# A change to a kernel

A Trainium2 kernel in raw Bass. Each change is traced through the code before it is run; then its result is given, and at the end why.

## The inputs

From the reference program:

~~~python
kernel_name = 'mk_hybrid_d1_jaxref_r8_6d8276'
~~~

The reference program's inputs, by name, type and shape:

~~~text
L0_attn_a_x: float32 [4, 1024, 256]
L0_attn_a_W_rvk: float32 [768, 256]
L0_attn_a_W_out: float32 [256, 256]
L0_attn_a_time_decay: float32 [256]
L0_attn_a_time_first: float32 [256]
L0_attn_b_wq: float32 [256, 256]
L0_attn_b_bq: float32 [256]
L0_attn_b_wk: float32 [256, 256]
L0_attn_b_bk: float32 [256]
L0_attn_b_wv: float32 [256, 256]
L0_attn_b_bv: float32 [256]
L0_attn_b_wg: float32 [256, 256]
L0_attn_b_bg: float32 [256]
L0_attn_b_wo: float32 [256, 256]
L0_attn_b_bo: float32 [256]
L0_attn_b_gn_w: float32 [256]
L0_attn_b_gn_b: float32 [256]
L0_attn_b_gamma: float32 [16]
L0_ffn_router_w: float32 [256, 64]
L0_ffn_router_bias: float32 [64]
L0_ffn_wg: float32 [64, 256, 64]
L0_ffn_wu: float32 [64, 256, 64]
L0_ffn_wd: float32 [64, 64, 256]
L0_ffn_swg: float32 [2, 256, 256]
L0_ffn_swu: float32 [2, 256, 256]
L0_ffn_swd: float32 [2, 256, 256]
~~~

## The kernel

This version passes the check below. Parts that the changes do not touch are left out, as marked.

~~~python
from contextlib import ExitStack
import concourse.bass as bass
from concourse import mybir
P = 128
F32 = mybir.dt.float32
BF16 = mybir.dt.bfloat16
I32 = mybir.dt.int32
U32 = mybir.dt.uint32
ALU = mybir.AluOpType
ACT = mybir.ActivationFunctionType
AX_X = mybir.AxisListType.X
EPS = 1e-5
class Arena:
    def __init__(self, tensor, floats):
        self.tensor, self.floats, self.at = tensor, floats, 0
# ... lines 16 to 42 left out
class Chain:
    def __init__(self, engine, sem, per_turn=0, turn=0, before=0):
        self.engine, self.sem, self.n = engine, sem, 0
        self.base = per_turn * turn + before
# ... lines 47 to 49 left out
    def settled(self):
        self.engine.wait_ge(self.sem, self.base + self.n)
# ... lines 52 to 58 left out
def time_mix(nc, k, x, w_rvk, w_out, time_decay, time_first):
    B, T, C = x.shape
    TB = T // P
    CH = C // P
    N = 512
    BLK = N // P
    HALVES = B * T // N
# ... lines 66 to 69 left out
    arena = k.arena
    arena.at = 0
# ... lines 72 to 75 left out
    first = arena.take(CH)
# ... lines 77 to 80 left out
    moments = arena.take(HALVES, BLK, 2)
    rstd = arena.take(HALVES, BLK)
    offset = arena.take(HALVES, BLK)
    xn = arena.take(2, BLK, C)
    xnt = arena.take(2, CH, N)
# ... lines 86 to 100 left out
    def place(n):
        return n // (2 * CH), n // CH % 2, n % CH
    with ExitStack() as ctx:
        sem = Sems(nc, ctx, "mix")
        rkv = [[ctx.enter_context(nc.psum_tensor(f"mix_{g}{c}", [P, N], F32)) for g in "kvr"] for c in range(2)]
        banks = [ctx.enter_context(nc.psum_tensor(f"mix_{g}", [P, N], F32)) for g in ("tp", "op")]
# ... lines 107 to 129 left out
        def _(act):
# ... lines 131 to 138 left out
            def copy_transposes(g):
                for c in range(CH):
                    act.wait_ge(sem("tp_full"), CH * g + c + 1)
                    act.activation(xnt[:, g % 2, c, :], banks[c][:, :], ACT.Copy).then_inc(sem("tp_read"), 1)
# ... lines 143 to 172 left out
            def normalise(g):
# ... lines 174 to 176 left out
                for j in range(BLK):
                    act.activation(xn[:, g % 2, j, :], k.res[:, BLK * g + j, :], ACT.Identity,
                                   bias=offset[:, g, j:j + 1], scale=rstd[:, g, j:j + 1]).then_inc(sem("xn_ready"), 1)
# ... lines 180 to 195 left out
        def _(pe):
            pe.wait_ge(k.const_ready, k.CONSTS)
            def transposes(g):
                for c in range(CH):
                    if g:
                        pe.wait_ge(sem("tp_read"), CH * (g - 1) + c + 1)
                    if g >= 4:
                        pe.wait_ge(sem("op_read"), CH * (g - 4) + c + 1)
                    for j in range(BLK):
                        if c == 0:
                            pe.wait_ge(sem("xn_ready"), BLK * g + j + 1)
                        last = pe.transpose(banks[c][:, j * P:(j + 1) * P], xn[:, g % 2, j, c * P:(c + 1) * P], k.ident[:, :])
                    last.then_inc(sem("tp_full"), 1)
# ... lines 209 to 220 left out
            def output(g):
                pe.wait_ge(sem("y_ready"), CH * (g + 1))
                for i, bank in enumerate(banks):
                    pe.wait_ge(sem("tp_read"), CH * min(g + 3, HALVES - 1) + i + 1)
                    if g:
                        pe.wait_ge(sem("op_read"), CH * (g - 1) + i + 1)
                    for j in range(2):
                        at = (2 * i + j) * P
                        for half in range(CH):
                            last = pe.matmul(bank[:, j * C:(j + 1) * C], yt[:, g % 2, half, at:at + P], wout[:, half, :],
                                             start=half == 0, stop=half == CH - 1)
                    last.then_inc(sem("op_full"), 1)
# ... lines 233 to 245 left out
        def _(pool):
# ... lines 247 to 249 left out
            def power(g):
                pool.wait_ge(sem("var_ready"), g + 1)
                steps.link(pool.tensor_tensor(rstd[:, g], rstd[:, g], k.minus_half[:, 0:BLK], ALU.pow))
                pool.tensor_tensor(offset[:, g], offset[:, g], rstd[:, g], ALU.mult).then_inc(sem("rstd_ready"), 1)
# ... lines 254 to 261 left out
        def _(dve):
# ... lines 263 to 269 left out
            steps = Chain(dve, sem("steps"))
# ... lines 271 to 278 left out
            def statistics(g):
                dve.wait_ge(sem(f"x{g}"), 16)
                for j in range(BLK):
                    steps.step(dve.bn_stats(stats[:, g, j, :], k.res[:, BLK * g + j, :]))
                steps.settled()
                for j in range(BLK):
                    steps.step(dve.bn_aggr(moments[:, g, j, :], stats[:, g, j, :]))
                steps.settled()
                steps.step(dve.tensor_scalar(rstd[:, g], moments[:, g, :, 1], EPS, None, ALU.add))
                steps.link(dve.tensor_scalar(offset[:, g], moments[:, g, :, 0], -1.0, None, ALU.mult))
                dve.sem_inc(sem("var_ready"), 1)
# ... lines 290 to 306 left out
                dve.wait_ge(sem("steps"), steps.n - 1)
# ... lines 308 to 340 left out
class Slots:
    TAIL = 8
    NOWHERE = 32768
# ... lines 344 to 351 left out
class Choices:
    def __init__(self, k, sem, ring, transfers, first=0):
        self.k, self.sem, self.ring, self.transfers, self.first = k, sem, ring, transfers, first
        self.G, self.K = ring.shape[1], ring.shape[2]
# ... lines 356 to 358 left out
    def gather(self, pool, t, apart=False):
        self.free(pool, t)
        for i in range(self.K):
            before = self.K * (t - self.first) + i - 2
            if apart and before >= 0:
                turn, place = divmod(before // self.K, self.G)
                pool.wait_ge(self.sem(f"in{(self.first + place) % self.G}_{i % 2}"),
# ... lines 366 to 376 left out
    def add_part(self, dve, pair, turn, place, i):
        k = self.k
        for j in range(2):
            if i == 0:
                for parity in range(min(self.transfers, 2)):
                    transfers = self.transfers // 2 if self.transfers > 1 else 1
                    dve.wait_ge(self.sem(f"in{place + j}_{parity}"), 16 * transfers * turn + 16 * transfers)
# ... lines 384 to 389 left out
    def add_tile(self, dve, t, turn, place):
        k = self.k
        tile = one_tile(k.res, t)
        for i in range(self.K):
            if i == 0:
                for parity in range(2):
                    dve.wait_ge(self.sem(f"in{place}_{parity}"), 16 * (self.K // 2) * (turn + 1))
# ... lines 397 to 403 left out
def experts(nc, k, phase, turn, scatters, early, sum_tiles, router_w, router_bias, w_gu, w_d, sw_gu, sw_d, out=None, first=None):
    NT, D = k.res.shape[1], k.res.shape[2]
    E = router_w.shape[1]
    F = w_d.shape[1]
    K = 4
    KH = D // P
    BLK = 4
    N = BLK * P
    NB = NT // BLK
    SH = sw_d.shape[0] // P
    NX = k.slots.tiles
    slots = k.slots
# ... lines 416 to 418 left out
    W = x_slots.shape[1]
    arena = k.arena
    arena.at = 0
    TRING, LRING, HRING = 4, 3, SH + 2
    xn = arena.take(NT, W)
# ... lines 424 to 428 left out
    place = arena.take(BLK, E)
    newer = arena.take(BLK, E)
# ... lines 431 to 434 left out
    xnt = [arena.take(KH, N)]
    assert arena.at <= E * D
    wd = arena.take(E, D, at=0)
    arena.at = E * D
# ... lines 439 to 442 left out
    rstd = arena.take(NB, BLK)
    offset = arena.take(NB, BLK)
# ... lines 445 to 468 left out
    moments = arena.take(NB, BLK, 2)
    best = arena.take(BLK, 8)
    which = arena.take(BLK, 8).bitcast(U32)
# ... lines 472 to 476 left out
    arena.at = at_experts
# ... lines 478 to 491 left out
    elif out is None:
        assert arena.at <= arena.floats
    G = 8
    if sum_tiles:
        arena.at = 0
        chosen_y = arena.take(G, K, D)
        late_sgu = arena.take(KH, 2 * SH * P)
        late_sd = arena.take(SH, D)
        late_xn = arena.take(max(len(FFN_LATER), 1), BLK, D)
        late_xnt = arena.take(2, KH * N).rearrange("p r (h n) -> p r h n", n=N)
        GRING, LATE_HRING = 3, 2 * SH
        late_sg = arena.take(GRING, N)
        late_sht = arena.take(LATE_HRING, N)
        assert arena.at <= E * D + 2 * KH * E * F
# ... lines 506 to 513 stand in the diff
    LANDED = 16 * BLK * K
    WD_LOADS = NB + 2
    assert 1 <= FB < NB - AHEAD + 2
    with ExitStack() as ctx:
        sem = Sems(nc, ctx, phase)
# ... lines 519 to 523 left out
        ranks = narrow[3][:, :].rearrange("p (j e) -> p j e", e=E)
        gate_ps = [wide[i][:, 0, :] for i in range(2)]
        up_ps = [wide[i][:, 1, :] for i in range(2)]
# ... lines 527 to 533 stand in the diff
                sp.wait_ge(sem(f"landed{n}"), LANDED)
        handed = {"slots": sem("slots_handed"), "y": sem("y_handed")}
        def hand_over(engine, what):
# ... lines 537 to 540 left out
        def route_sync(sp):
# ... lines 542 to 549 left out
            for n in range(NB):
                if n == NB - 2:
# ... lines 552 to 555 left out
                    sp.dma_start(expert_row[0:1], slots.expert.rearrange("(o n) -> o n", o=1)).then_inc(sem("expert_in"), 16)
# ... lines 557 to 561 left out
                if n < NB - 1:
                    wait_landed(sp, n)
                    if n < DONE:
                        sp.wait_ge(sem("tp_full"), KH * (turn_of[n] + 1))
# ... lines 566 to 569 left out
        def route_tensor(pe):
            def transposes(n, h):
                pe.wait_ge(sem("xn_done"), BLK * (n + 1))
                if turn_of[n]:
                    pe.wait_ge(sem("tp_read"), KH * turn_of[n] + h)
                for j in range(BLK):
                    last = pe.transpose(tp_of(n, h)[:, j * P:(j + 1) * P], xn[:, BLK * n + j, h * P:(h + 1) * P],
                                        k.ident[:, :])
                last.then_inc(sem("tp_full"), 1)
            def logits(n):
                pe.wait_ge(sem("tp_read"), KH * (turn_of[n] + 1))
                if n:
                    pe.wait_ge(sem("lg_copied"), n)
                for j in range(BLK):
                    for h in range(KH):
                        last = pe.matmul(lg[:, j, :], xnt[n % TRING][:, h, j * P:(j + 1) * P], rw[:, h, :],
                                         start=h == 0, stop=h == KH - 1)
                last.then_inc(sem("lg_full"), 1)
            def rank(n):
                pe.wait_ge(sem("chosen_ready"), n + 1)
                if n:
                    pe.wait_ge(sem("ranks_read"), n)
                pe.matmul(ranks[:, 0:BLK, :], k.tri_bf[:, :], chosen[:, :], start=True, stop=False, skip_group_check=True)
                for back in range(1, BLK):
                    pe.matmul(ranks[:, back:BLK, :], k.ones_bf[:, :], chosen[:, 0:(BLK - back) * E],
                              start=False, stop=back == BLK - 1, skip_group_check=True)
                for j in range(BLK):
                    last = pe.matmul(ranks[:, BLK, :], k.ones_bf[:, :], chosen[:, j * E:(j + 1) * E],
                                     start=j == 0, stop=j == BLK - 1, skip_group_check=True)
                last.then_inc(sem("ranked"), 1)
            def gate_up(n, j):
                q = SH * n + j
                pe.wait_ge(sem("tp_read"), KH * (turn_of[n] + 1))
# ... lines 603 to 620 left out
            if first:
                pe.sem_inc(sem("lg_full"), DONE)
                pe.sem_inc(sem("ranked"), DONE)
# ... lines 624 to 669 left out
            pe.wait_ge(sem("tp_full"), KH * NB)
# ... lines 671 to 675 left out
        def route_scalar(act):
# ... lines 677 to 683 left out
            def keep_transposes(n, h):
                act.wait_ge(sem("tp_full"), KH * turn_of[n] + h + 1)
                if n >= TRING:
                    if n - TRING < FB:
                        act.wait_ge(sem("gu_full"), SH * (n - TRING + 1))
                    act.wait_ge(sem("lg_full"), n - TRING + 1)
                act.activation(xnt[n % TRING][:, h, :], tp_of(n, h)[:, :], ACT.Copy).then_inc(sem("tp_read"), 1)
            def keep_logits(n):
                act.wait_ge(sem("lg_biased"), n + 1)
                if n >= LRING:
                    act.wait_ge(sem("picks_done"), n - LRING + 1)
                act.activation(logit[n % LRING], lg[:, :, :], ACT.Copy).then_inc(sem("lg_copied"), 1)
# ... lines 696 to 701 left out
            if first:
                act.sem_inc(sem("xn_done"), BLK * DONE)
                act.sem_inc(sem("lg_copied"), DONE)
                normalise(2)
                for n in (2, 0, 1):
                    keep_transposes(n, 0)
# ... lines 708 to 713 stand in the diff
                normalise(0, 2)
                keep_transposes(0, 0)
                keep_transposes(0, 1)
                normalise(1)
                keep_logits(0)
                keep_transposes(1, 0)
                keep_transposes(1, 1)
                normalise(2)
                keep_transposes(2, 0)
                keep_transposes(2, 1)
                keep_logits(1)
                silu(0, 0)
                normalise(3)
                keep_logits(2)
# ... lines 728 to 748 left out
            act.wait_ge(sem("tp_read"), KH * NB)
# ... lines 750 to 752 left out
            hand_over(act, "slots")
        def route_gpsimd(pool):
            pool.iota(tile_no[0:NX // 2], [[P, 2]], base=0, channel_multiplier=2 * P,
                      allow_small_or_imprecise_dtypes=True).then_inc(sem("tables"), 1)
            powers = Chain(pool, sem("power_steps"))
            def power(first, end):
                pool.wait_ge(sem("var_ready"), end)
                powers.link(pool.tensor_tensor(rstd[:, first:end], rstd[:, first:end],
                                               k.minus_half[:, 0:BLK * (end - first)].rearrange("p (n j) -> p n j", j=BLK),
                                               ALU.pow))
                pool.tensor_tensor(offset[:, first:end], offset[:, first:end], rstd[:, first:end], ALU.mult)\
                    .then_inc(sem("moments_ready"), end - first)
            if scatters:
                pool.iota(xn[:, BLK * DONE:, D + K:D + 2 * K], [[K * P, NT - BLK * DONE], [1, K]],
                          base=K * P * BLK * DONE - slots.NOWHERE, channel_multiplier=K,
                          allow_small_or_imprecise_dtypes=True).then_inc(sem("tables"), 1)
            else:
# ... lines 770 to 788 stand in the diff
                                                out_offset=bass.IndirectOffsetOnAxis(ap=slot[:, t, i:i + 1], axis=0))\
                            .then_inc(sem(f"landed{n}"), 16)
                if n == DONE and first:
                    power(SEEN + 2, NB)
                if n == 1 and not first:
                    power(5, NB)
            pool.wait_ge(sem("moments_ready"), NB)
            hand_over(pool, "slots")
        def route_vector(dve):
            steps = Chain(dve, sem("steps"))
            def statistics(n):
                for j in range(BLK):
                    steps.step(dve.bn_stats(stats[:, j, :], k.res[:, BLK * n + j, :]))
                steps.settled()
                for j in range(BLK):
                    steps.step(dve.bn_aggr(moments[:, n, j], stats[:, j, :]))
                steps.settled()
                steps.step(dve.tensor_scalar(rstd[:, n], moments[:, n, :, 1], EPS, None, ALU.add))
                steps.link(dve.tensor_scalar(offset[:, n], moments[:, n, :, 0], -1.0, None, ALU.mult))
                dve.sem_inc(sem("var_ready"), 1)
# ... lines 809 to 837 left out
            def slots_of(n):
# ... lines 839 to 885 left out
            def pick_gates(n):
                by_choice = hot[n % LRING].rearrange("p (t i) e -> p t i e", i=K)
                dve.wait_ge(sem("lg_copied"), n + 1)
                steps.link(dve.tensor_tensor(picked.rearrange("p (t i) e -> p t i e", i=K), by_choice,
                                             logit[n % LRING].unsqueeze(2).to_broadcast([P, BLK, K, E]), ALU.mult))
                steps.link(dve.tensor_reduce(gate[:, BLK * n:BLK * (n + 1), :].rearrange("p t i -> p (t i)"), picked,
                                             AX_X, ALU.add))
                dve.sem_inc(sem("picks_done"), 1)
# ... lines 894 to 904 left out
            def name_pages():
# ... lines 906 to 908 left out
                dve.wait_ge(sem("tables"), 1)
# ... lines 910 to 915 left out
            if first:
                dve.sem_inc(sem("var_ready"), SEEN)
                dve.sem_inc(sem("lg_biased"), DONE)
                dve.sem_inc(sem("ranks_read"), DONE)
# ... lines 920 to 933 stand in the diff
                normalise_first(2)
                for n in range(2, 5):
                    statistics(n)
                choose(0)
                slots_of(0)
                statistics(5)
                choose(1)
                slots_of(1)
                multiply(0, 0)
                choose(2)
                pick_gates(0)
                multiply(0, 1)
                slots_of(2)
                pick_gates(1)
                statistics(6)
# ... lines 949 to 999 left out
        def experts_sync(sp):
# ... lines 1001 to 1009 left out
            sp.wait_ge(sem(f"landed{NB - 1}"), LANDED)
# ... lines 1011 to 1032 left out
            def transposes(n):
                pe.wait_ge(exp_sem(f"x_in{n % XRING}"), 16 * (n // XRING + 1))
                if n >= 2:
                    pe.wait_ge(exp_sem("xt_read"), n - 1)
                for j in range(2):
                    for h in range(KH):
                        last = pe.transpose(xt_ps[n % 2][:, (j * KH + h) * P:(j * KH + h + 1) * P],
                                            xin[:, n % XRING, j, h * P:(h + 1) * P], k.ident[:, :])
                last.then_inc(exp_sem("xt_full"), 1)
# ... lines 1042 to 1210 left out
        choices = Choices(k, sum_sem, chosen_y, 1) if sum_tiles else None
# ... lines 1212 to 1228 left out
        def sum_tensor(pe):
            def transposes(m, h):
                pe.wait_ge(sum_sem("xn_done"), m + 1)
                if m or h:
                    pe.wait_ge(sum_sem("tp_read"), KH * m + h)
                for j in range(BLK):
                    last = pe.transpose(tp[:, j * P:(j + 1) * P], late_xn[:, m, j, h * P:(h + 1) * P], k.ident[:, :])
                last.then_inc(sum_sem("tp_full"), 1)
            def gate_up(q):
                m, j = q // SH, q % SH
                pe.wait_ge(sum_sem("tp_read"), KH * (m + 1))
# ... lines 1240 to 1276 left out
        def sum_scalar(act):
# ... lines 1278 to 1285 left out
            def keep_transposes(m, h):
                act.wait_ge(sum_sem("tp_full"), KH * m + h + 1)
                if m >= 2:
                    act.wait_ge(sum_sem("gu_full"), SH * (m - 1))
                act.activation(late_xnt[:, m % 2, h, :], tp[:, :], ACT.Copy).then_inc(sum_sem("tp_read"), 1)
# ... lines 1291 to 1366 left out
        def _(dve):
            route_vector(dve)
            experts_vector(dve)
# ... lines 1370 to 1376 stand in the diff
        self.landed = k.first_landed
        self.D = k.res.shape[2]
        self.BLK, self.K, self.E = 4, k.gate.shape[2], experts
        BLK, K, E, R = self.BLK, self.K, self.E, self.ROUTED
        KH, NB = self.D // P, k.res.shape[1] // BLK
        W = self.D + k.slots.TAIL
        here = arena.at
        arena.at = arena.floats - (NB + 8) * E - 192
        self.TOP = arena.at
        self.ends = arena.take(NB, E)
        self.count = arena.take(2, E)
        self.rows = arena.take(2, E).bitcast(I32)
        self.place_of = arena.take(E)
# ... lines 1390 to 1406 stand in the diff
        self.chosen = [arena.take(BLK * E // 2).bitcast(BF16) for _ in range(R)]
        self.slot_f = arena.take(BLK * K)
        self.row = arena.take(BLK * K).bitcast(I32)
        self.within = arena.take(BLK * K).bitcast(I32)
        self.odd = arena.take(BLK * K).bitcast(I32)
        self.over = arena.take(E).bitcast(I32)
# ... lines 1413 to 1420 stand in the diff
        arena.at = here
    def load(self, sp):
# ... lines 1423 to 1425 left out
    def statistics(self, dve, steps, n):
        for j in range(self.BLK):
            steps.step(dve.bn_stats(self.stats[:, j, :], self.k.res[:, self.BLK * n + j, :]))
        steps.settled()
        for j in range(self.BLK):
            steps.step(dve.bn_aggr(self.moments[:, n, j], self.stats[:, j, :]))
        steps.settled()
        steps.step(dve.tensor_scalar(self.rstd[:, n], self.moments[:, n, :, 1], EPS, None, ALU.add))
        steps.link(dve.tensor_scalar(self.offset[:, n], self.moments[:, n, :, 0], -1.0, None, ALU.mult))
        dve.sem_inc(self.sem("first_var"), 1)
    def power(self, pool, powers, first, end):
        pool.wait_ge(self.sem("first_var"), end)
        here = self.rstd[:, first:end]
        powers.link(pool.tensor_tensor(here, here, self.k.minus_half[:, 0:self.BLK * (end - first)]
                                       .rearrange("p (n j) -> p n j", j=self.BLK), ALU.pow))
        pool.tensor_tensor(self.offset[:, first:end], self.offset[:, first:end], here, ALU.mult)\
            .then_inc(self.sem("first_rstd"), end - first)
    def normalise(self, act, t):
        n, j = t // self.BLK, t % self.BLK
        act.wait_ge(self.sem("first_rstd"), n + 1)
        act.activation(self.xn[:, t, 0:self.D], self.k.res[:, t, :], ACT.Identity, bias=self.offset[:, n, j:j + 1],
                       scale=self.rstd[:, n, j:j + 1]).then_inc(self.sem("first_xn"), 1)
# ... lines 1448 to 1455 stand in the diff
            last.then_inc(self.sem("first_tp"), 1)
    def keep_transposes(self, act, n, banks):
        for h, bank in enumerate(banks):
            act.wait_ge(self.sem("first_tp"), 2 * n + h + 1)
            act.activation(self.xnt[n][:, h, :], bank[:, :], ACT.Copy).then_inc(self.sem("first_xnt"), 1)
    def logits_of(self, bank, n):
        at = n * self.BLK * self.E
        return bank[:, at:at + self.BLK * self.E].rearrange("p (j e) -> p j e", e=self.E)
    def logits(self, pe, n, bank):
        pe.wait_ge(self.sem("first_w"), 32)
        pe.wait_ge(self.sem("first_xnt"), 2 * self.ROUTED)
        lg = self.logits_of(bank, n)
        for j in range(self.BLK):
            for h in range(2):
                last = pe.matmul(lg[:, j, :], self.xnt[n][:, h, j * P:(j + 1) * P], self.rw[:, h, :],
                                 start=h == 0, stop=h == 1)
        last.then_inc(self.sem("first_lg"), 1)
    def keep_logits(self, act, bank):
        act.wait_ge(self.sem("first_lg"), self.ROUTED)
        act.activation(self.logit.rearrange("p n j e -> p (n j e)"), bank[:, 0:self.ROUTED * self.BLK * self.E], ACT.Copy)\
            .then_inc(self.sem("first_logit"), 1)
    def choose(self, dve, steps, n):
        BLK, K, E = self.BLK, self.K, self.E
# ... lines 1479 to 1498 left out
    def rank(self, pe, n, bank):
        BLK, E = self.BLK, self.E
# ... lines 1501 to 1503 left out
        if n:
            pe.wait_ge(self.sem("first_read"), n)
# ... lines 1506 to 1513 left out
    def pick_gates(self, dve, steps, n):
        BLK, K, E = self.BLK, self.K, self.E
        steps.link(dve.tensor_tensor(self.picked.rearrange("p (t i) e -> p t i e", i=K),
                                     self.hot[n].rearrange("p (t i) e -> p t i e", i=K),
                                     self.logit[:, n].unsqueeze(2).to_broadcast([P, BLK, K, E]), ALU.mult))
        steps.link(dve.tensor_reduce(self.k.gate[:, BLK * n:BLK * (n + 1), :].rearrange("p t i -> p (t i)"), self.picked,
                                     AX_X, ALU.add))
    def places(self, dve, steps, n, bank):
        BLK, K, E = self.BLK, self.K, self.E
# ... lines 1523 to 1525 left out
        place, count, rows, ends, shift = self.place, self.count, self.rows, self.ends, self.shift
# ... lines 1527 to 1533 left out
        dve.sem_inc(self.sem("first_read"), 1)
# ... lines 1535 to 1549 left out
    def slots_of(self, dve, steps, n):
        BLK, K, E = self.BLK, self.K, self.E
        now = n % 2
        steps.link(dve.tensor_tensor(self.picked.rearrange("p (t i) e -> p t i e", i=K),
                                     self.hot[n].rearrange("p (t i) e -> p t i e", i=K),
                                     self.place.unsqueeze(2).to_broadcast([P, BLK, K, E]), ALU.mult))
# ... lines 1556 to 1562 left out
        dve.sem_inc(self.sem("first_slots"), 1)
# ... lines 1564 to 1566 left out
        steps.step(dve.tensor_tensor(self.place_of, self.count[:, now], self.shift, ALU.add))
        steps.link(dve.tensor_tensor(self.rows_of, self.rows[:, now], self.shift, ALU.add))
    def number_pairs(self, pool):
# ... lines 1570 to 1583 stand in the diff
def retention(nc, k, w_qk, w_vg, w_o, b_q, b_k, b_vg, b_o, gn_w, gn_b, gamma, sw_gu, sw_d, router_w, router_bias, batches):
    B = batches
    NT, D = k.res.shape[1], k.res.shape[2]
    TB = NT // B
    HEADS = gamma.shape[0]
    DH = D // HEADS
    CH = D // P
    HC = HEADS // CH
    GR = 4
    BLK = 4
    N = BLK * P
    T = TB * P
    H = TB // BLK
    COUNT = float(T * DH)
    assert DH * 2 * GR == P and H == 2 and CH == 2
    arena = k.arena
    arena.at = 0
    G = TB
# ... lines 1602 to 1616 left out
    moments = arena.take(BLK, 2)
    rstd = arena.take(BLK)
    offset = arena.take(BLK)
    xn = arena.take(TB, D)
    xnt = arena.take(H, CH, N)
# ... lines 1622 to 1631 left out
    update = arena.take(CH, P)
# ... lines 1633 to 1638 left out
    W = 3 * P + 1
# ... lines 1640 to 1649 left out
    first = FirstBlocks(k, router_w.shape[1], router_w, router_bias, masked_at + GR * 4 * P)
# ... lines 1651 to 1665 left out
    with ExitStack() as ctx:
        sem = Sems(nc, ctx, "ret")
        first.sem = sem
        choices = Choices(k, sem, chosen_y, k.gate.shape[2])
# ... lines 1670 to 1673 left out
        sc = [bank(f"sc{g}") for g in range(GR)]
# ... lines 1675 to 1685 left out
        PJ_T = 3 * CH
# ... lines 1687 to 1699 left out
        def _(sp):
# ... lines 1701 to 1732 left out
            sp.wait_ge(sem("added"), 2 * choices.K * (TB // 2 * (B - 1) + BLK // 2))
            first.load(sp)
        @block.tensor
        def _(pe):
# ... lines 1737 to 1790 left out
            def chunks(b):
                def output_of(j):
# ... lines 1793 to 1795 left out
                    pe.wait_ge(sem("masked_ready"), GR * (TB * b + j + 1))
# ... lines 1797 to 1813 left out
                for j in range(TB):
# ... lines 1815 to 1820 left out
                    for c in range(CH):
                        for g in range(GR):
                            if c == 0:
                                pe.wait_ge(sem("sc_read"), GR * (TB * b + j) + g + 1)
# ... lines 1825 to 1844 left out
            def output(b, last_one=False):
                for i in range(TB // 2):
                    pe.wait_ge(sem("rt_read"), RT_TURN * b + TB + 2 + max(i, 1))
                    if i == 0 and not last_one:
                        pe.wait_ge(sem("gated"), CH * (b + 1))
                    if i % (BLK // 2) == 0 and last_one:
                        pe.wait_ge(sem("gated"), CH * (b + 1 + i // (BLK // 2)))
                    for j in range(2):
                        for c in range(CH):
                            at = (2 * i + j) * P
                            last = pe.matmul(outs[i % 2][:, j * D:(j + 1) * D], ret[:, c, at:at + P], wo[:, c, :],
                                             start=c == 0, stop=c == CH - 1)
                    last.then_inc(sem("rt_full"), 1)
# ... lines 1858 to 1885 left out
            for g in range(GR):
                pe.matmul(sc[g][:, :], reverse, turned[:, g].rearrange("p c q n -> p (c q n)"), start=True, stop=True)\
                    .then_inc(sem("decay_turned"), 1)
            for b in range(B - 1):
                ending = b == B - 2
                chunks(b)
                transpose_x(b + 1, 0)
# ... lines 1893 to 1921 stand in the diff
        @block.scalar
        def _(act):
# ... lines 1924 to 1939 left out
            def normalise(b, h):
                act.wait_ge(sem("rstd_ready"), H * b + h + 1)
                for j in range(BLK):
                    act.activation(xn[:, BLK * h + j, :], one_tile(k.res, TB * b + BLK * h + j), ACT.Identity,
                                   bias=offset[:, j:j + 1], scale=rstd[:, j:j + 1]).then_inc(sem("xn_ready"), 1)
# ... lines 1945 to 1947 left out
            def copy_xt(b, h, first=False):
                act.wait_ge(sem("tp_full"), tp_project(b, h, first) + 1)
                act.activation(xnt[:, h, 0, :], tpx[0][:, :], ACT.Copy).then_inc(sem("tp_read"), 1)
                act.wait_ge(sem("tx_full"), H * b + h + 1)
                act.activation(xnt[:, h, 1, :], tpx[1][:, :], ACT.Copy).then_inc(sem("tx_read"), 1)
# ... lines 1953 to 1955 left out
            def add_bias(b, h, uses):
# ... lines 1957 to 1979 left out
            def chunks(b):
                for j in range(TB):
# ... lines 1982 to 1986 left out
                    if b == B - 2 and j >= TB // 2:
                        act.wait_ge(sem("added"), 2 * choices.K * (TB // 2 * (B - 1) + BLK // 2))
# ... lines 1989 to 2011 left out
            add_bias(0, 0, range(2 * CH))
            normalise(0, 1)
            act.wait_ge(sem("w_vg"), 16 * LOADS)
            add_bias(0, 0, range(2 * CH, PJ_T))
            copy_xt(0, 1, first=True)
            add_bias(0, 1, range(PJ_T))
            for g in range(GR):
                act.wait_ge(sem("decay_turned"), g + 1)
                act.activation(decay[:, g].rearrange("p c q n -> p (c q n)"), sc[g][:, :], ACT.Copy)\
                    .then_inc(sem("decay_ready"), 1)
            for b in range(B - 1):
                chunks(b)
# ... lines 2024 to 2034 stand in the diff
                copy_xt(b + 1, 1)
                add_bias(b + 1, 1, range(3))
                squares(b)
                add_bias(b + 1, 1, range(3, PJ_T))
            chunks(B - 1)
            squares(B - 1)
# ... lines 2041 to 2047 left out
        def _(pool):
            powers_made = Chain(pool, sem("power_steps"))
            def layernorm_power(n):
                pool.wait_ge(sem("var_ready"), n + 1)
                powers_made.link(pool.tensor_tensor(rstd, rstd, k.minus_half[:, 0:BLK], ALU.pow))
                pool.tensor_tensor(offset, offset, rstd, ALU.mult).then_inc(sem("rstd_ready"), 1)
# ... lines 2054 to 2075 left out
            def constants():
# ... lines 2077 to 2081 left out
                pool.affine_select(out=reverse, in_=reverse, compare_op=ALU.not_equal, fill=1.0, base=1 - P,
                                   pattern=[[1, P]], channel_multiplier=1).then_inc(sem("reverse"), 1)
                pool.wait_ge(sem("blocks"), 1)
                cells = blocks.rearrange("p (a b) -> p a b", b=DH)
                pool.affine_select(out=cells, in_=cells, compare_op=ALU.is_ge, fill=0.0, base=0,
                                   pattern=[[-DH, HC], [0, DH]], channel_multiplier=1).then_inc(sem("blocks"), 1)
                pool.wait_ge(sem("blocks"), 2)
                pool.affine_select(out=cells, in_=cells, compare_op=ALU.is_ge, fill=0.0, base=DH - 1,
                                   pattern=[[DH, HC], [0, DH]], channel_multiplier=-1).then_inc(sem("blocks"), 1)
# ... lines 2091 to 2112 left out
            for b in range(B - 1):
# ... lines 2114 to 2128 left out
                if more:
                    gather(b + 2, range(4, 6))
                if b == B - 3:
# ... lines 2132 to 2143 stand in the diff
            dve.sem_inc(sem("rt_read"), 1)
            dve.sem_inc(sem("up_read"), 1)
            dve.sem_inc(sem("pjv_read"), 2)
            def statistics(b, h):
                choices.settled(dve, TB // 2 * b + BLK // 2 * (h + 1))
# ... lines 2149 to 2155 left out
                for j in range(BLK):
                    steps.step(dve.bn_aggr(moments[:, j, :], stats[:, j, :]))
# ... lines 2158 to 2176 left out
            def keep_values(b, h):
                for m in range(PJ_T, PJ_USES):
                    dve.wait_ge(sem("pj_full"), pj_project(b, h) + m + 1)
                    for i in range(2):
                        t = BLK * h + 2 * (m - PJ_T) + i
                        place = values[:, t].rearrange("p g (s d) -> p g s d", d=DH)[:, :, 0:3:2, :]
# ... lines 2183 to 2185 left out
            def chunk(b, j):
# ... lines 2187 to 2189 left out
                for g in range(GR):
                    dve.wait_ge(sem("sc_full"), GR * (TB * b + j) + g + 1)
                    dve.tensor_tensor(masked[:, j % 2, g, :], sc[g][:, :], decay[:, g].rearrange("p c q n -> p (c q n)"),
                                      ALU.mult).then_inc(sem("sc_read"), 1)
                dve.wait_ge(sem("sc_read"), GR + GR * (TB * b + j + 1))
                dve.sem_inc(sem("masked_ready"), GR)
# ... lines 2196 to 2246 left out
            def output(b, pairs=range(TB // 2)):
                dve.wait_ge(sem("bias_added"), b + 1)
                for i in pairs:
                    dve.wait_ge(sem("rt_full"), RT_TURN * b + TB + 2 + i + 1)
                    tiles = k.res[:, bass.ds(TB * b + 2 * i, 2), :]
                    dve.tensor_tensor(tiles, tiles, outs[i % 2][:, :].rearrange("p (j d) -> p j d", d=D), ALU.add)\
                        .then_inc(sem("rt_read"), 1)
# ... lines 2254 to 2298 left out
            dve.wait_ge(sem("decay_ready"), GR)
            dve.sem_inc(sem("sc_read"), GR)
# ... lines 2301 to 2306 left out
            looking = Chain(dve, sem("first_steps"))
            for b in range(B - 1):
# ... lines 2309 to 2311 left out
                add_choices(b + 1, 3)
                if b == B - 2:
                    statistics(b + 1, 1)
# ... lines 2315 to 2330 stand in the diff
                    statistics(b + 1, 1)
                    if b == B - 3:
                        first.statistics(dve, looking, 0)
# ... lines 2334 to 2336 left out
                    if b == B - 3:
                        first.statistics(dve, looking, 1)
# ... lines 2339 to 2341 left out
                    output(b, range(2))
                    add_tile(b + 2, 3)
                    output(b, range(2, TB // 2))
                    statistics(b + 2, 0)
            chunks(B - 1)
# ... lines 2347 to 2356 stand in the diff
class Kept:
    CONSTS = 7
    def __init__(self, nc, ctx):
# ... lines 2360 to 2373 left out
        self.slots = Slots(nc, 32 * P, 256, 64, 4)
# ... lines 2375 to 2379 left out
        self.arena = Arena(sb("arena", [P, floats], F32), floats)
# ... lines 2381 to 2388 left out
    def make_constants(self, pool):
# ... lines 2390 to 2396 left out
        pool.iota(self.iota64[:, :], [[1, 64]], base=0, channel_multiplier=0,
                  allow_small_or_imprecise_dtypes=True).then_inc(made, 1)
        pool.wait_ge(made, self.CONSTS)
        pool.affine_select(out=self.ident[:, :], in_=self.ident[:, :], compare_op=ALU.not_equal, fill=1.0, base=0,
                           pattern=[[-1, P]], channel_multiplier=1).then_inc(self.const_ready, 1)
        pool.affine_select(out=self.tri_bf[:, :], in_=self.tri_bf[:, :], compare_op=ALU.is_gt, fill=0.0, base=0,
                           pattern=[[1, P]], channel_multiplier=-1).then_inc(self.const_ready, 1)
# ... lines 2404 to 2411 left out
        first = retention(nc, k, w_qk, w_vg, w_o, b_q, b_k, b_vg, b_o, gn_w, gn_b, gamma, sw_gu, sw_d, router_w, router_bias, x.shape[0])
# ... lines 2413 to 2419 left out
    D = g[a + "x"].shape[-1]
# ... lines 2421 to 2452 left out
~~~

## The check

Each version is built for the chip and then run in the instruction-level simulator with its race detector on. The run must end, and the outputs must be finite and agree with the reference within bounds. A version can fail by a data race, a semaphore race, a deadlock, NaN or inf, wrong values, a read of memory that it has not written, or a refusal by the build. The simulator fills memory that was never written with NaN and refuses most reads of bytes that still belong to an earlier tile.

## Change 1, to the kernel above

~~~diff
--- before.py
+++ after.py
@@ -506,8 +506,9 @@
     if first:
         ends, count, rows = first.ends, first.count, first.rows
         place_of, rows_of, shift = first.place_of, first.rows_of, first.shift
-    SEEN = first.BLOCKS if first else 0
+    SEEN = first.SEEN if first else 0
     DONE = first.ROUTED if first else 0
+    SENT = first.SENT if first else 0
     order = [DONE] + list(range(DONE)) + list(range(DONE + 1, NB))
     turn_of = {n: at for at, n in enumerate(order)}
     AHEAD = 3
@@ -527,7 +528,7 @@
         def tp_of(n, h):
             return narrow[1][:, :] if turn_of[n] == 0 and h else tp
         def wait_landed(sp, n):
-            if n < DONE:
+            if n < SENT:
                 for parity in range(2):
                     sp.wait_ge(first.landed[parity], LANDED // 2 * (n + 1))
             else:
@@ -708,6 +709,7 @@
                     keep_transposes(n, 1)
                 keep_logits(2)
                 silu(0, 0)
+                act.wait_ge(sem("first_picked"), 1)
                 normalise(3)
                 silu(0, 1)
             else:
@@ -770,19 +772,20 @@
                 pool.memset(xn[:, :, D:W], 0.0).then_inc(sem("tables"), 1)
             if first:
                 pool.sem_inc(sem("moments_ready"), SEEN)
-                power(SEEN, SEEN + 2)
             else:
                 power(0, 1)
                 power(1, 2)
                 power(2, 5)
             pool.wait_ge(k.slots_zeroed, 16 * k.ZEROINGS)
             pool.wait_ge(sem("tables"), 2)
-            for n in range(DONE, NB):
+            for n in range(SENT, NB):
                 pool.wait_ge(sem("xn_done"), BLK * (n + 1))
                 pool.wait_ge(sem("slots_ready"), n + 2 if n else 1)
                 for j in range(BLK):
                     if n == 0 and j == BLK // 2:
                         pool.wait_ge(sem("slots_ready"), 2)
+                    if first and n == SENT and j == BLK // 2:
+                        power(SEEN, SEEN + 2)
                     t = BLK * n + j
                     for i in range(K):
                         pool.indirect_dma_start(out=x_slots, in_=xn[:, t, :], in_offset=None,
@@ -920,14 +923,16 @@
                 dve.sem_inc(sem("chosen_ready"), DONE)
                 dve.sem_inc(sem("picks_done"), DONE)
                 dve.sem_inc(sem("slots_ready"), DONE + 1)
+                first.pick_gates(dve, steps, 1)
+                dve.sem_inc(sem("first_picked"), 1)
+                statistics(3)
                 statistics(4)
-                statistics(5)
                 choose(2)
                 multiply(0, 0)
                 slots_of(2)
                 multiply(0, 1)
-                statistics(6)
-                statistics(7)
+                for n in range(5, NB):
+                    statistics(n)
             else:
                 statistics(0)
                 statistics(1)
@@ -1370,7 +1375,7 @@
             if sum_tiles:
                 sum_vector(dve)
 class FirstBlocks:
-    BLOCKS, ROUTED = 4, 2
+    SEEN, ROUTED, SENT = 3, 2, 1
     def __init__(self, k, experts, router_w, router_bias, spare_at):
         arena, self.k, self.sem = k.arena, k, None
         self.router_w, self.router_bias = router_w, router_bias
@@ -1390,17 +1395,20 @@
         self.rows_of = arena.take(E)
         self.shift = arena.take(E)
         self.stats = arena.take(BLK, 6)
-        self.moments = arena.take(self.BLOCKS, BLK, 2)
-        self.rstd = arena.take(self.BLOCKS, BLK)
-        self.offset = arena.take(self.BLOCKS, BLK)
+        self.moments = arena.take(self.SEEN, BLK, 2)
+        self.rstd = arena.take(self.SEEN, BLK)
+        self.offset = arena.take(self.SEEN, BLK)
         arena.at = 0
         self.xn = arena.take(BLK * R, W)
+        self.xnt = [arena.take(KH, BLK * P), arena.take(KH, BLK * P, at=spare_at)]
         self.rw = arena.take(KH, E)
         self.bias = arena.take(E)
+        assert arena.at >= 3 * BLK * W
         self.logit = arena.take(R, BLK, E)
-        self.xnt = [arena.take(KH, BLK * P), arena.take(KH, BLK * P, at=spare_at)]
         self.EARLY_END = arena.at
         arena.at = 4 * K * self.D
+        self.place = arena.take(BLK, E)
+        self.newer = arena.take(BLK, E)
         self.biased = arena.take(BLK, E)
         self.best = arena.take(BLK, 8)
         self.which = arena.take(BLK, 8).bitcast(U32)
@@ -1413,8 +1421,7 @@
         self.fresh = arena.take(E)
         self.since = arena.take(E)
         self.moved = arena.take(E)
-        self.place = arena.take(BLK, E)
-        self.newer = arena.take(BLK, E)
+        arena.at = max(arena.at, 5 * BLK * W)
         self.picked = arena.take(BLK * K, E)
         self.hot = [arena.take(BLK * K * E // 2).bitcast(BF16).rearrange("p (t e) -> p t e", e=E) for _ in range(R)]
         assert arena.at <= 8 * K * self.D
@@ -1448,8 +1455,8 @@
     def transposes(self, pe, n, banks):
         pe.wait_ge(self.sem("first_xn"), self.BLK * (n + 1))
         for h, bank in enumerate(banks):
-            if n:
-                pe.wait_ge(self.sem("first_xnt"), 2 * (n - 1) + h + 1)
+            if n and h:
+                pe.wait_ge(self.sem("first_xnt"), 1)
             for j in range(self.BLK):
                 last = pe.transpose(bank[:, j * P:(j + 1) * P], self.xn[:, self.BLK * n + j, h * P:(h + 1) * P],
                                     self.k.ident[:, :])
@@ -1570,14 +1577,14 @@
         K, D = self.K, self.D
         pool.iota(self.xn[:, :, D + K:D + 2 * K], [[K * P, self.BLK * self.ROUTED], [1, K]], base=-self.k.slots.NOWHERE,
                   channel_multiplier=K, allow_small_or_imprecise_dtypes=True).then_inc(self.sem("first_numbers"), 1)
-    def scatter(self, pool, n, turns):
+    def scatter(self, pool):
         pool.wait_ge(self.sem("first_numbers"), 1)
-        pool.wait_ge(self.sem("first_xn"), self.BLK * (n + 1))
-        pool.wait_ge(self.sem("first_slots"), n + 1)
-        for at in turns:
-            t, i = self.BLK * n + at // self.K, at % self.K
-            if self.K * t + i >= 2:
-                pool.wait_ge(self.landed[at % 2], 16 * ((self.K * t + i) // 2))
+        pool.wait_ge(self.sem("first_xn"), self.BLK)
+        pool.wait_ge(self.sem("first_slots"), 1)
+        for at in range(self.BLK * self.K):
+            t, i = at // self.K, at % self.K
+            if at >= 2:
+                pool.wait_ge(self.landed[at % 2], 16 * (at // 2))
             pool.indirect_dma_start(out=self.k.slots.x, in_=self.xn[:, t, :], in_offset=None,
                                     out_offset=bass.IndirectOffsetOnAxis(ap=self.k.slot[:, t, i:i + 1], axis=0))\
                 .then_inc(self.landed[at % 2], 16)
@@ -1893,29 +1900,28 @@
                 if ending:
                     pe.wait_ge(sem("sc_read"), GR + GR * TB * (b + 1))
                     first.transposes(pe, 0, sc[1:3])
+                    first.transposes(pe, 1, sc[0:2])
                 pe.wait_ge(sem("rt_read"), RT_TURN * b + TB + 1)
                 pe.wait_ge(sem("up_read"), 1 + UP_TURN * (b + 1))
                 project(b + 1, 0, range(CH))
                 if ending:
-                    first.transposes(pe, 1, sc[1:3])
+                    first.logits(pe, 0, sc[2])
+                    first.logits(pe, 1, sc[2])
                 project(b + 1, 0, range(CH, 2 * CH))
-                if ending:
-                    first.logits(pe, 0, sc[1])
-                    first.logits(pe, 1, sc[1])
                 group_sum(b, 0)
                 project(b + 1, 0, range(2 * CH, PJ_USES))
                 if ending:
-                    first.rank(pe, 0, sc[2])
+                    first.rank(pe, 0, sc[1])
                 transpose_x(b + 1, 1)
                 project(b + 1, 1, range(5))
-                if ending:
-                    first.rank(pe, 1, sc[2])
                 group_sum(b, 1)
                 project(b + 1, 1, range(5, PJ_USES))
                 output(b)
             pe.wait_ge(sem("first_logit"), 1)
-            pe.wait_ge(sem("first_read"), 2)
+            pe.wait_ge(sem("first_read"), 1)
             chunks(B - 1)
+            pe.wait_ge(sem("sc_read"), GR + GR * TB * B)
+            first.rank(pe, 1, sc[1])
             group_sum(B - 1, 0)
             group_sum(B - 1, 1)
             output(B - 1, last_one=True)
@@ -2024,11 +2030,10 @@
                 copy_xt(b + 1, 0)
                 if b == B - 2:
                     first.keep_transposes(act, 0, sc[1:3])
+                    first.keep_transposes(act, 1, sc[0:2])
                     add_bias(b + 1, 0, range(CH))
-                    first.keep_transposes(act, 1, sc[1:3])
-                    add_bias(b + 1, 0, range(CH, 2 * CH))
-                    first.keep_logits(act, sc[1])
-                    add_bias(b + 1, 0, range(2 * CH, PJ_T))
+                    first.keep_logits(act, sc[2])
+                    add_bias(b + 1, 0, range(CH, PJ_T))
                 else:
                     add_bias(b + 1, 0, range(PJ_T))
                 normalise(b + 1, 1)
@@ -2132,12 +2137,9 @@
                     first.power(pool, powers_made, 0, 2)
             pool.wait_ge(sem("added"), 2 * choices.K * (TB // 2 * (B - 1) + BLK // 2))
             first.number_pairs(pool)
-            first.scatter(pool, 0, range(BLK * choices.K))
+            first.scatter(pool)
             first.power(pool, powers_made, 2, 3)
-            first.scatter(pool, 1, range(6))
             group_power(B - 1)
-            first.scatter(pool, 1, range(6, BLK * choices.K))
-            first.power(pool, powers_made, 3, 4)
         @block.vector
         def _(dve):
             dve.sem_inc(sem("tp_read"), 1)
@@ -2315,16 +2317,13 @@
                     first.choose(dve, looking, 0)
                     mean(b)
                     keep_values(b + 1, 0)
+                    first.places(dve, looking, 0, sc[1])
+                    first.slots_of(dve, looking, 0)
                     first.choose(dve, looking, 1)
-                    first.places(dve, looking, 0, sc[2])
-                    first.slots_of(dve, looking, 0)
                     variance(b)
                     gate(b)
                     keep_values(b + 1, 1)
-                    first.places(dve, looking, 1, sc[2])
-                    output(b, range(2))
-                    first.slots_of(dve, looking, 1)
-                    output(b, range(2, TB // 2))
+                    output(b)
                     first.statistics(dve, looking, 2)
                 else:
                     mean(b)
@@ -2347,10 +2346,10 @@
             first.pick_gates(dve, looking, 0)
             sum_rows(B - 1)
             mean(B - 1)
-            first.pick_gates(dve, looking, 1)
+            first.places(dve, looking, 1, sc[1])
             variance(B - 1)
             gate_last(B - 1)
-            first.statistics(dve, looking, 3)
+            first.slots_of(dve, looking, 1)
             output(B - 1)
             dve.wait_ge(sem("rt_read"), 1 + RT_TURN * B)
     return first
~~~

### Trace

1. Hunks in order.
- `experts` head: `SEEN = first.SEEN` (was `BLOCKS`, 4, now 3), with new `SENT` (1).
- `wait_landed`: `first.landed` only for n < 1.
- Scalar: `wait_ge(sem("first_picked"), 1)` before `normalise(3)`.
- Pool: `power(SEEN, SEEN + 2)` moves into the scatter loop, which now starts at `SENT`.
- Vector: `first.pick_gates(dve, steps, 1)`, the `first_picked` increment, statistics 3 and 4, then 5 to NB-1 later.
- `FirstBlocks`: three blocks of moments; `xnt[0]` moves before `rw`, `bias`, `logit`; `place` and `newer` move to the front; `picked` and `hot` start no lower than 5*BLK*W.
- `transposes`: waits `first_xnt` >= 1, only for n = 1, h = 1.
- `scatter`: block 0 only.
- PE in retention: both transpose pairs together (sc[1:3], sc[0:2]), logits in sc[2], ranks in sc[1], rank(1) after `chunks(B - 1)`.
- Scalar in retention: matching copies.
- Pool in retention: block 1 scatter and power(3, 4) removed.
- DVE in retention: places and slots_of reordered; `pick_gates(1)` and statistics 3 leave.

2. Retention banks. Is sc[1] overwritten before its copy? `transposes(0)` fills sc[1], sc[2]; `transposes(1)` fills sc[0], then sc[1]. The copy of sc[1] is the first `first_xnt` increment, and the wait for 1 precedes the second use. sc[0] was last read under `sc_read`, waited just before. `logits` waits `first_xnt` >= 4, so sc[2] (second copy) is read. This is ordered.

3. `keep_logits` reads sc[2] after `first_lg` 2. rank(0) writes sc[1], whose last reader, the fourth copy, was covered by `first_xnt` 4 in the earlier PE logits. Before `chunks(B - 1)` reuses the banks, PE waits `first_logit` 1 and `first_read` 1. For rank(1), `sc_read` starts at GR and gains GR*TB*B over all batches, so GR + GR*TB*B is reachable and means every score read ended.

4. Deadlock between rank(1) and DVE? PE issues rank(1) before `group_sum(B - 1, 0)`, and needs `first_read` 1 (given in iteration B-2) and the chosen set of block 1 (`choose(1)`, also iteration B-2). DVE's `places(1)` stands after `mean(B - 1)`, and PE runs both before and through the group sum without needing places(1). No cycle appears in the printed lines.

5. Values through `place`: DVE order is places(0), slots_of(0), places(1), slots_of(1); each slots_of consumes its own places.

6. Counts in the expert phase. `xn_done` gets BLK*DONE = 8, `slots_ready` gets 3. Pool at n = 1 waits 8 and 3, both met. At j = 2 it runs power(3, 5), waiting `var_ready` 5 = 3 + statistics 3 and 4, which wait on nothing of Pool's. n = 2 waits `slots_ready` 4, from slots_of(2); later power(5, NB) waits for statistics 5 to NB-1. For `landed1`, 16 scatters of 16 give 256 = LANDED. These close.

7. Layout of `FirstBlocks`, with K = 4, BLK = 4, D = 256, W = 256 + 8 = 264, E = 64 (`Slots(nc, 32 * P, 256, 64, 4)`), in floats per partition:
- `xn` 8*264: 0 to 2112
- `xnt[0]` 1024: to 3136
- `rw` 128: to 3264; `bias` 64: to 3328
- assert 3328 >= 3168 holds
- `logit` 512: 3328 to 3840; its block 1 half is 3584 to 3840
- from 4096: place to 4352, newer to 4608, biased to 4864, best to 4896, which to 4928, chosen to 5184, slot_f/row/within/odd to 5248, over to 5312, fresh/since/moved to 5504
- max(5504, 5280) = 5504; `picked` to 6528, `hot[0]` to 7040, `hot[1]` to 7552, under 8192.
The build's asserts hold.

8. `pick_gates(1)` now runs in the expert phase. It reads `self.hot[1]` (7040 to 7552) and `self.logit[:, 1]` (3584 to 3840), and writes `picked` (5504 to 6528). The expert phase takes `xn = arena.take(NT, W)` with `arena.at = 0`, so tile t lies at 264*t. Which expert-phase writes reach these bytes?

9. Scalar writes: `normalise(2)` covers tiles 8 to 11, 2112 to 3168, below `logit`. `normalise(3)` covers 3168 to 4224, which contains `logit`, and is held by `first_picked`. Blocks after it follow in the scalar program, after the same wait. The scalar side is closed.

10. Pool writes: near the start of `route_gpsimd`, `if scatters:` runs `pool.iota(xn[:, BLK * DONE:, D + K:D + 2 * K], ...)`, tiles 8 to 31, floats 264*t + 260 to 264*t + 264.
- t = 8: 2372 to 2376, inside dead `xnt[0]`.
- t = 12: 3428 to 3432, inside `logit` block 0, already consumed.
- t = 13: 3692 to 3696, inside `logit` block 1 (j = 1, experts 44 to 47).
- t = 21: 5804 to 5808, inside `picked`.
- t = 26: 7124 to 7128, and t = 27: 7388 to 7392, both inside `hot[1]`.
- t = 31: 8444 to 8448, outside.
If `scatters` were false, the memset of `xn[:, :, D:W]` covers the same tails and more, so either branch overlaps.

11. Does anything order that iota against `pick_gates(1)`? Before it Pool issues `tile_no` iota and builds a Chain; `power` is only defined there. No wait is printed. `first_picked` is waited on by the scalar engine alone. Pool's waits on `tables`, `slots_zeroed` and `xn_done` all stand after the iota. On DVE, the lines before `pick_gates(1)` are increments; the `tables` wait is in `name_pages`, and a wait there would put the iota first and corrupt the operands anyway. The Trainium skill says that engines are independent processors ordered only through semaphores. The previous version ran `pick_gates(1)` inside retention, before Pool's handover into this phase, so its bytes were dead by then.

12. Could a left-out wait ahead of `route_gpsimd` help? The diff adds no Pool wait on `first_picked`, and the pick is new on this side of the boundary. Nothing printed closes it.

13. Weighing. The banks, counts and space sums hold. The fault is the unordered Pool write of tile tails over DVE's `logit`, `hot[1]` reads and `picked` writes. Damaged gates would follow on some schedules, but the unordered access is met first. Forecast: a data race on the SBUF arena early in the first expert phase.

Verdict before the run: it fails with a data race (chance of passing: 8 in 100).

### Result

The version failed with a data race.

~~~text
RaceCondition: Single-core race (core 0)
READ(arena) without proper synchronization with prior op WRITE(arena) which is Pool instruction #759, but this READ is only synchronized with Pool instructions through #757.
Prior Instruction I-21266 :  PL Iota out=[dt.float32@arena_set+2372:[[44288, 128], [264, 24], [1, 4]]] pattern=[[512, 24], [1, 4]] base=-28672 channel_multiplier=4  update:S[moe2_tables]++1
Current Instruction I-22361 : DVE TensorTensor out=[dt.float32@arena_set+5504:[[44288, 128], [1, 1024]]] in=[dt.bfloat16@arena_set+14080:[[88576, 128], [1, 1024]], dt.float32@arena_set+3584:[[44288, 128], [64, 4], [0, 4], [1, 64]]] op=AluOpType.mult  update:S[moe2_steps]++1
~~~

## Trying a fix

Steps 10 and 11 found this. Iota #759, `arena_set+2372`, writes xn tails from tile 8. The pick reads logit at 3584 and hot at bf16 14080 (float 7040), and writes picked at 5504. Pool must wait for `first_picked` ahead of either branch writing tails.

~~~diff
--- before.py
+++ after.py
@@ -765,4 +765,6 @@
                 pool.tensor_tensor(offset[:, first:end], offset[:, first:end], rstd[:, first:end], ALU.mult)\
                     .then_inc(sem("moments_ready"), end - first)
+            if first:
+                pool.wait_ge(sem("first_picked"), 1)
             if scatters:
                 pool.iota(xn[:, BLK * DONE:, D + K:D + 2 * K], [[K * P, NT - BLK * DONE], [1, K]],
~~~

The wait puts the tail iota after both instructions of `pick_gates(1)`, so its reads and its write of `picked` are covered. The pick needs nothing that Pool produces later in this phase, so no cycle appears, and the count of 1 is reached once. The `tile_no` iota stays ahead of the wait and likely lies outside these bytes. The remaining risk is a later fault hidden by this one, such as a left-out load or a bank reuse. Chance of passing: 83 in 100.

The patched version passed the check.

The pass confirms that one Pool wait on `first_picked` closes the race and that no deadlock follows in the simulator; the patched version was not run on a chip. It cures the fault and keeps the whole change, but the tail iota, and everything Pool issues after it, can no longer overlap the pick. The wait also stands ahead of the memset branch. That `tile_no` lies outside these bytes was a guess at left-out lines. That `first_picked` is raised only after both instructions of the pick have completed rests on `Chain.link`, whose lines are left out too.

## Why change 1 failed

The deciding rule is the Trainium skill's architecture page: engines are independent and ordered only through semaphores. Before the change, `first.pick_gates(dve, looking, 1)` ran inside `retention`, ahead of the expert phase's tail iota; `first_picked`, which replaced that protection, held back only the scalar engine. A chip could be harmed too: an early iota replaces logits and selectors, and `picked` can overwrite pair numbers in four tile tails.

The trace in hindsight. Step 10 decided it, with step 11 finding no ordering, and the message bears out the layout sum of step 7. Step 10 names one hit in `picked`, 5804; there are four, 5540, 5804, 6068 and 6332, so the list is incomplete, though each number given is right. Step 13 is wrong in one detail, the place it forecasts: the semaphores in the message are `moe2_tables` and `moe2_steps`, so the race lies in the expert phase that follows `retention`, which is not the first one, since `retention` itself already adds the choices of an earlier expert phase.

Step 11 is also wrong in a detail: the wait in `name_pages` is for a `tables` count of 1, which the `tile_no` iota meets alone, so that wait ahead of the pick would not put the tail iota first.

Steps 3 and 4 rested partly on left-out lines of `rank` and `chunks`, and steps 11 and 12 on the left-out phase boundary. "Synchronized with Pool instructions through #757" settles the doubt in step 12: no hidden wait covered the iota. The patched version keeps the bank order of steps 2 to 4 unchanged and passes.

To carry over. When a computation moves across a phase boundary in a reused arena, list every engine's early writes in the new phase, including strided tile tails, against its operands and scratch. Each overlapping writer must be ordered against the computation, for example by its own engine's program order and waits or through a chain of waits; a wait on one engine does not by itself hold another.
